# A change to a kernel

A Trainium2 kernel in Tile. Each change is traced through the code before it is run; then its result is given, and at the end why.

## The inputs

From the reference program:

~~~python
kernel_name = 'mk_seq_postln_d1_jaxref_r4_c9e7ab'
_drawn_inputs = setup_inputs
def setup_inputs(seed: int=0):
    np.random.seed(seed)
    _w = jnp.asarray
    def _L0_attn_setup():
        import jax, jax.numpy as jnp
        import numpy as np
        B, T, D_MODEL, D_STATE = (8, 512, 256, 64)
        key = jax.random.key(seed)
        ks = jax.random.split(key, 11)
        def lecun(k, shape):
            fan_in = shape[0]
            return jax.random.normal(k, shape, jnp.float32) / jnp.sqrt(jnp.float32(fan_in))
        return {'x': jax.random.normal(ks[0], (B, T, D_MODEL), jnp.float32), 'W_in': lecun(ks[1], (D_MODEL, D_STATE)), 'b_in': jnp.zeros((D_STATE,), jnp.float32), 'W_gate': lecun(ks[2], (D_MODEL, D_MODEL)), 'b_gate': jnp.zeros((D_MODEL,), jnp.float32), 'A': lecun(ks[3], (D_STATE, D_STATE)), 'Bm': lecun(ks[4], (D_STATE, D_STATE)), 'C': lecun(ks[5], (D_MODEL, D_STATE)), 'D': lecun(ks[6], (D_MODEL, D_STATE)), 'W_out': lecun(ks[7], (D_MODEL, D_MODEL)), 'b_out': jnp.zeros((D_MODEL,), jnp.float32)}
    _L0_attn_in = _L0_attn_setup()
    def _L0_ffn_setup():
        import jax, jax.numpy as jnp
        import numpy as np
        def _binarize(w):
            alpha = jax.lax.stop_gradient(jnp.mean(jnp.abs(w), axis=1, keepdims=True))
            bw = alpha * jnp.sign(w)
            return w + jax.lax.stop_gradient(bw - w)
        key = jax.random.key(seed)
        k1, k2, k3, k4, k5 = jax.random.split(key, 5)
        D, H = (256, 1024)
        x = jax.random.normal(k1, (64, 196, D), dtype=jnp.float32)
        w1 = jax.random.normal(k2, (H, D), dtype=jnp.float32) * 0.02
        b1 = jax.random.normal(k3, (H,), dtype=jnp.float32) * 0.02
        w2 = jax.random.normal(k4, (D, H), dtype=jnp.float32) * 0.02
        b2 = jax.random.normal(k5, (D,), dtype=jnp.float32) * 0.02
        return {'x': x, 'w1': w1, 'b1': b1, 'w2': w2, 'b2': b2}
    _L0_ffn_in = _L0_ffn_setup()
    _d = {'L0_attn_x': _L0_attn_in['x'], 'L0_attn_W_in': _L0_attn_in['W_in'], 'L0_attn_b_in': _L0_attn_in['b_in'], 'L0_attn_W_gate': _L0_attn_in['W_gate'], 'L0_attn_b_gate': _L0_attn_in['b_gate'], 'L0_attn_A': _L0_attn_in['A'], 'L0_attn_Bm': _L0_attn_in['Bm'], 'L0_attn_C': _L0_attn_in['C'], 'L0_attn_D': _L0_attn_in['D'], 'L0_attn_W_out': _L0_attn_in['W_out'], 'L0_attn_b_out': _L0_attn_in['b_out'], 'L0_ffn_w1': _L0_ffn_in['w1'], 'L0_ffn_b1': _L0_ffn_in['b1'], 'L0_ffn_w2': _L0_ffn_in['w2'], 'L0_ffn_b2': _L0_ffn_in['b2']}
    _x0 = _d['L0_attn_x']
    _d['L0_attn_x'] = jax.random.normal(jax.random.fold_in(jax.random.key(seed), 1), (2, 4096, 256), dtype=_x0.dtype)
    del _x0
    return _d
def setup_inputs(seed=0):
    import zlib
    import numpy as np
    out = dict(_drawn_inputs(seed))
    spreads = {'L0_attn_b_in': (0.0, 0.52), 'L0_attn_b_gate': (0.0, 0.727), 'L0_attn_b_out': (0.0, 0.1)}
    factors = {'L0_ffn_b1': 8.0, 'L0_ffn_b2': 2.923}
    for name, (base, spread) in spreads.items():
        noise = np.random.default_rng([zlib.crc32(name.encode()), seed]).standard_normal(out[name].shape)
        drawn = base * np.exp(spread * noise) if base else spread * noise
        out[name] = jnp.asarray(drawn.astype(out[name].dtype))
    for name, factor in factors.items():
        out[name] = (out[name] * factor).astype(out[name].dtype)
    return out
~~~

## The kernel

This version passes the check below.

~~~python
from contextlib import ExitStack
import concourse.bass as bass
import concourse.tile as tile
from concourse import mybir
from concourse._compat import with_exitstack
from concourse.masks import make_identity
FP = mybir.dt.float32
FR = mybir.dt.float32r
I32 = mybir.dt.int32
AF = mybir.ActivationFunctionType
ALU = mybir.AluOpType
AX = mybir.AxisListType
PSUM = bass.MemoryType.PSUM
P = 128
B, T, DM, S, H = 2, 4096, 256, 64, 1024
KD = DM // P
KH = H // P
SEG = 64
L = T // SEG
WARM = 48
N = 512
HN = N // 2
SPC = N // SEG
NC = L // SPC
TB = N // P
EPS = 1e-5
TOL = 2.0**-20
TGB = 9
XTB = 8
OB = 1
ROWS = (slice(0, S), slice(S, P))
@with_exitstack
def gated_recurrence_then_binary_ffn(
    ctx: ExitStack,
    tc: tile.TileContext,
    x: bass.AP,
    xT: bass.AP,
    W_in: bass.AP,
    b_in: bass.AP,
    W_gate: bass.AP,
    b_gate: bass.AP,
    AB: bass.AP,
    CD: bass.AP,
    W_out: bass.AP,
    b_out: bass.AP,
    w1: bass.AP,
    w1T: bass.AP,
    b1: bass.AP,
    w2T: bass.AP,
    b2: bass.AP,
    out: bass.AP,
):
    nc = tc.nc
    cp = ctx.enter_context(tc.tile_pool(name="const", bufs=1))
    xp = ctx.enter_context(tc.tile_pool(name="xin", bufs=2))
    wk = ctx.enter_context(tc.tile_pool(name="work", bufs=2))
    sm = ctx.enter_context(tc.tile_pool(name="small", bufs=4))
    p_s = ctx.enter_context(tc.tile_pool(name="p_s", bufs=1, space=PSUM))
    p_m = ctx.enter_context(tc.tile_pool(name="p_m", bufs=1, space=PSUM))
    p_1 = ctx.enter_context(tc.tile_pool(name="p_1", bufs=3, space=PSUM))
    p_2 = ctx.enter_context(tc.tile_pool(name="p_2", bufs=1, space=PSUM))
    st = [cp.tile([P, L + 1, SEG], FP, name=f"st{b}") for b in range(B)]
    h_of = [st[b][ROWS[b]] for b in range(B)]
    u_of = [st[b][ROWS[1 - b]] for b in range(B)]
    w_in = cp.tile([P, KD, S], FP, name="w_in")
    ab = cp.tile([P, B, S], FP, name="ab")
    cd = cp.tile([P, B, DM], FP, name="cd")
    w_gate = cp.tile([P, KD, DM], FP, name="w_gate")
    w_out = cp.tile([P, KD, DM], FP, name="w_out")
    sg1 = cp.tile([P, KD, H], FR, name="sg1")
    sg2 = cp.tile([P, KH, DM], FR, name="sg2")
    bin_c = cp.tile([P, 1], FP, name="bin_c")
    bg_c = cp.tile([P, KD], FP, name="bg_c")
    b1_c = cp.tile([P, KH], FP, name="b1_c")
    al1 = cp.tile([P, KH], FP, name="al1")
    al2 = wk.tile([P, 2, DM], FP, tag="y", name="al2", bufs=1)
    bo_r = cp.tile([P, DM], FP, name="bo_r")
    b2_r = cp.tile([P, DM], FP, name="b2_r")
    al2_r = cp.tile([P, DM], FP, name="al2_r")
    ident = cp.tile([P, P], FP, name="ident")
    ones = cp.tile([P, P], FP, name="ones")
    neg_half = cp.tile([P, TB], FP, name="neg_half")
    cnt = cp.tile([P, 2], FP, name="cnt")
    flag = cp.tile([1, 1], I32, name="flag")
    flag_f = cp.tile([1, 1], FP, name="flag_f")
    x_tiles = {}
    def load_xT(b, c):
        x_tiles[b, c] = xp.tile([P, KD, N], FP, tag="xt", name=f"xt{b}_{c}", bufs=XTB)
        nc.sync.dma_start(out=x_tiles[b, c], in_=xT[b, c])
    u_order = [(i + (L - WARM) // SPC) % NC for i in range(NC)]
    nc.scalar.dma_start(out=w_in, in_=W_in)
    for k in range(KD):
        for b in range(B):
            c = u_order[0]
            if k == 0:
                x_tiles[b, c] = xp.tile([P, KD, N], FP, tag="xt", name=f"xt{b}_{c}", bufs=XTB)
            nc.sync.dma_start(out=x_tiles[b, c][:, k, :], in_=xT[b, c][:, k, :])
    nc.scalar.dma_start(out=bin_c, in_=b_in)
    nc.scalar.dma_start(out=ab, in_=AB)
    nc.scalar.dma_start(out=bg_c, in_=b_gate)
    nc.scalar.dma_start(out=w_gate, in_=W_gate)
    for b in range(B):
        nc.gpsimd.memset(h_of[b][:, L - WARM, :], 0.0)
        nc.gpsimd.memset(h_of[b][:, 0, 0:1], 0.0)
    nc.gpsimd.memset(ones, 1.0)
    nc.gpsimd.memset(neg_half, -0.5)
    make_identity(nc, ident)
    nc.scalar.activation(flag_f, neg_half[0:1, 0:1], AF.Gelu)
    nc.vector.tensor_scalar(bg_c, bg_c, 0.5, None, ALU.mult)
    def u_chunk(c):
        ps = p_1.tile([P, N], FP, tag="h", name=f"ps_u{c}")
        for k in range(KD):
            for i in range(2):
                for b in range(B):
                    nc.tensor.matmul(
                        ps[ROWS[1 - b], bass.ts(i, HN)],
                        w_in[:, k, :],
                        x_tiles[b, c][:, k, bass.ts(i, HN)],
                        start=k == 0 and i == 0,
                        stop=k == KD - 1,
                        skip_group_check=True,
                    )
                if k == KD - 1 and i == 1:
                    for b in range(B):
                        r = ROWS[1 - b]
                        nc.vector.tensor_scalar(
                            u_of[b][:, bass.ts(c, SPC), :].rearrange("p j k -> p (j k)"),
                            ps[r, :],
                            bin_c[r, :],
                            None,
                            ALU.add,
                        )
                yield
    p_h = p_s.tile([P, SEG], FP, name="ps_s")
    def steps(j):
        for b in range(B):
            nc.tensor.matmul(
                p_h[ROWS[b], :], ab[:, b, :], st[b][:, j, :], start=True, stop=True
            )
        for b in range(B):
            nc.scalar.activation(h_of[b][:, j + 1, :], p_h[ROWS[b], :], AF.Tanh)
    def first_states():
        for b in range(B):
            nc.scalar.copy(h_of[b][:, 0, 1:SEG], h_of[b][:, L, 0 : SEG - 1])
    def compare():
        d = cp.tile([P, SEG - 1], FP, name="d")
        for b in range(B):
            r = ROWS[b]
            nc.vector.tensor_sub(d[r, :], h_of[b][:, L, 0 : SEG - 1], h_of[b][:, 0, 1:SEG])
        nc.vector.tensor_mul(d, d, d)
        nc.vector.tensor_scalar(d, d, TOL * TOL, None, ALU.is_le)
        nc.vector.tensor_reduce(cnt[:, 0:1], d, AX.X, ALU.add)
    def count():
        ps = p_1.tile([P, N], FP, tag="h", name="ps_cnt")
        nc.tensor.matmul(ps[0:1, 0:1], ones[:, 0:1], cnt[:, 0:1], start=True, stop=True)
        nc.vector.tensor_copy(flag, ps[0:1, 0:1])
    def load_weights():
        nc.sync.dma_start(out=cd, in_=CD)
        nc.sync.dma_start(out=w_out, in_=W_out)
        nc.sync.dma_start(out=bo_r, in_=b_out.partition_broadcast(P))
        nc.sync.dma_start(out=b2_r, in_=b2.partition_broadcast(P))
        nc.sync.dma_start(out=b1_c, in_=b1)
    def halve_weights():
        nc.vector.tensor_scalar(w_out, w_out, 0.5, None, ALU.mult)
        nc.vector.tensor_scalar(bo_r, bo_r, 0.5, None, ALU.mult)
    def signs(dst, src, nm):
        for i in range(2):
            neg = wk.tile([P, N], FP, tag="xlo", name=f"neg{nm}_{i}")
            nc.vector.tensor_scalar(neg, src[:, bass.ts(i, N)], 0.0, None, ALU.is_lt)
            nc.vector.scalar_tensor_tensor(
                dst[:, bass.ts(i, N)], src[:, bass.ts(i, N)], 0.0, neg, ALU.is_gt, ALU.subtract
            )
    w_tiles = {}
    def load_w(n):
        half = bass.ts(n % 2, KH // 2)
        if n < 2:
            t = wk.tile([P, H], FP, tag="h", name=f"w1t{n}")
            nc.sync.dma_start(out=t, in_=w1T[:, n, :])
            t2 = wk.tile([P, KH // 2, DM], FP, tag="xhi", name=f"w1n{n}")
            nc.sync.dma_start(out=t2, in_=w1[:, half, :])
            w_tiles[n] = t, t2
        else:
            t = wk.tile([P, KH // 2, DM], FP, tag="h", name=f"w2t{n}")
            nc.sync.dma_start(out=t, in_=w2T[:, half, :])
            w_tiles[n] = t, None
    def prepare_w(n):
        half = bass.ts(n % 2, KH // 2)
        t, t2 = w_tiles[n]
        if n < 2:
            nc.vector.tensor_reduce(al1[:, half], t2, AX.X, ALU.add, apply_absolute_value=True)
            nc.vector.tensor_scalar(al1[:, half], al1[:, half], 1.0 / DM, None, ALU.mult)
            signs(sg1[:, n, :], t, f"a{n}")
        else:
            nc.vector.tensor_reduce(
                al2[:, n % 2, :],
                t.rearrange("p j d -> p d j"),
                AX.X,
                ALU.add,
                apply_absolute_value=True,
            )
            signs(
                sg2[:, half, :].rearrange("p j d -> p (j d)"),
                t.rearrange("p j d -> p (j d)"),
                f"b{n}",
            )
    def mean_w2():
        ps = p_1.tile([P, N], FP, tag="h", name="ps_al2")
        for i in range(2):
            nc.tensor.matmul(ps[:, :DM], ones, al2[:, i, :], start=i == 0, stop=i == 1)
        nc.vector.tensor_scalar(al2_r, ps[:, :DM], 1.0 / H, None, ALU.mult)
        yield
    def stats(r, name, blocks=range(TB)):
        cut = slice(blocks[0], blocks[-1] + 1)
        bs = sm.tile([P, TB, 6], FP, tag="bs", name=f"bs_{name}")
        mv = sm.tile([P, TB, 2], FP, tag="mv", name=f"mv_{name}")
        rs = sm.tile([P, TB], FP, tag="rs", name=f"rs_{name}")
        for i in blocks:
            nc.vector.bn_stats(bs[:, i, :], r[:, i, :])
        for i in blocks:
            nc.vector.bn_aggr(mv[:, i, :], bs[:, i, :])
        nc.vector.tensor_scalar(rs[:, cut], mv[:, cut, 1], EPS, None, ALU.add)
        nc.gpsimd.tensor_tensor(rs[:, cut], rs[:, cut], neg_half[:, cut], ALU.pow)
        return mv, rs
    waiting = None
    def later(what, *args):
        if waiting is None:
            what(*args)
        else:
            waiting.append((what, args))
    class Chunk:
        def __init__(self, b, c, name, at=lambda a, b, c: a[b, c], x_tile=None):
            self.b, self.c, self.nm, self.at, self.xt = b, c, name, at, x_tile
        def load_x(self):
            self.xt = xp.tile([P, KD, N], FP, tag="xt", name=f"xt_{self.nm}", bufs=XTB)
            nc.sync.dma_start(out=self.xt, in_=self.at(xT, self.b, self.c))
        def load(self):
            b, c, nm = self.b, self.c, self.nm
            self.hu = xp.tile([P, N], FP, tag="hu", name=f"hu{nm}", bufs=3)
            for r, src in (
                (ROWS[b], h_of[b][:, bass.ds(c * SPC + 1, SPC), :]),
                (ROWS[1 - b], u_of[b][:, bass.ds(c * SPC, SPC), :]),
            ):
                nc.sync.dma_start(out=self.hu[r, :], in_=src.rearrange("p j k -> p (j k)"))
            self.xn = xp.tile([P, TB, DM], FP, tag="xn", name=f"xn{nm}", bufs=4)
            nc.sync.dma_start(out=self.xn, in_=self.at(x, b, c))
            nc.gpsimd.tensor_tensor(
                self.xn, self.xn, bo_r.unsqueeze(1).to_broadcast([P, TB, DM]), ALU.add
            )
        def gate(self):
            self.t = wk.tile([P, KD, N], FP, tag="tg", name=f"tg{self.nm}", bufs=TGB)
            for m in range(KD):
                ps = p_1.tile([P, N], FP, tag="h", name=f"ps_g{self.nm}_{m}")
                for k in range(KD):
                    for i in range(2):
                        nc.tensor.matmul(
                            ps[:, bass.ts(i, HN)],
                            w_gate[:, k, bass.ts(m, P)],
                            self.xt[:, k, bass.ts(i, HN)],
                            start=k == 0 and i == 0,
                            stop=k == KD - 1,
                            skip_group_check=True,
                        )
                        if k == KD - 1 and i == 1:
                            later(self.tanh, m, ps)
                        yield
        def tanh(self, m, ps):
            nc.scalar.activation(
                self.t[:, m, :], ps, AF.Tanh, bias=bg_c[:, m : m + 1], scale=0.5
            )
        def mix(self):
            nm, xt_ = self.nm, self.xt
            ps = p_m.tile([P, KD, N], FP, tag="m", name=f"ps_y{nm}")
            for m in range(KD):
                nc.tensor.matmul(
                    ps[:, m, :], cd[:, self.b, bass.ts(m, P)], self.hu, start=True, stop=True
                )
                if m < KD - 1:
                    yield
            d = wk.tile([P, KD, N], FP, tag="y", name=f"d{nm}", bufs=1)
            nc.vector.tensor_sub(d, ps, xt_)
            nc.vector.scalar_tensor_tensor(d, self.t, 1.0, d, ALU.add, ALU.mult)
            y = self.y = self.t
            nc.vector.scalar_tensor_tensor(y, xt_, 2.0, d, ALU.mult, ALU.add)
            yield
        def project(self, half, pool=p_m, tag="m"):
            nm = self.nm
            if half == 0:
                self.ps_z = pool.tile([P, TB, DM], FP, tag=tag, name=f"ps_z{nm}")
            last = (half + 1) * TB // 2 - 1
            for i in range(half * TB // 2, last + 1):
                for k in range(KD):
                    nc.tensor.matmul(
                        self.ps_z[:, i, :],
                        self.y[:, k, bass.ts(i, P)],
                        w_out[:, k, :],
                        start=k == 0,
                        stop=k == KD - 1,
                    )
                if i < last:
                    yield
            if half == 1:
                x1 = self.x1 = self.xn
                nc.vector.scalar_tensor_tensor(x1, self.xn, 2.0, self.ps_z, ALU.mult, ALU.add)
                self.st1 = stats(x1, f"a{nm}")
            yield
        def norm(self):
            mv, rs = self.st1
            nm = sm.tile([P, TB], FP, tag="nm", name=f"nm_{self.nm}")
            nc.vector.scalar_tensor_tensor(nm, mv[:, :, 0], -1.0, rs, ALU.mult, ALU.mult)
            for i in range(TB):
                r = self.x1[:, i, :]
                nc.scalar.activation(r, r, AF.Identity, bias=nm[:, i : i + 1], scale=rs[:, i : i + 1])
            yield
        def turn(self):
            nm = self.nm
            ps = p_m.tile([P, KD, N], FP, tag="m", name=f"ps_t{nm}")
            for k in range(KD):
                for i in range(TB):
                    nc.tensor.transpose(
                        ps[:, k, bass.ts(i, P)], self.x1[:, i, bass.ts(k, P)], ident
                    )
            self.hi = wk.tile([P, KD, N], FR, tag="xhi", name=f"xhi{nm}")
            self.lo = wk.tile([P, KD, N], FR, tag="xlo", name=f"xlo{nm}")
            nc.scalar.copy(self.hi, ps)
            nc.vector.tensor_sub(self.lo, ps, self.hi.bitcast(FP))
            nc.gpsimd.tensor_tensor(
                self.x1, self.x1, b2_r.unsqueeze(1).to_broadcast([P, TB, DM]), ALU.add
            )
            self.h = {}
            yield
        def up(self, g):
            nm = f"{self.nm}_{g}"
            h = wk.tile([P, 2, N], FP, tag="h", name=f"h{nm}")
            for i in range(2):
                j = 2 * g + i
                ps = p_1.tile([P, N], FP, tag="h", name=f"ps_h{nm}_{i}")
                for n, (k, part) in enumerate((k, p) for k in range(KD) for p in (self.hi, self.lo)):
                    nc.tensor.matmul(
                        ps,
                        sg1[:, k, bass.ts(j, P)],
                        part[:, k, :],
                        start=n == 0,
                        stop=n == 2 * KD - 1,
                    )
                nc.scalar.activation(
                    h[:, i, :],
                    ps,
                    AF.Gelu,
                    bias=b1_c[:, j : j + 1],
                    scale=al1[:, j : j + 1],
                )
                if i == 0:
                    yield
            hi = wk.tile([P, 2, N], FR, tag="hhi", name=f"hhi{nm}", bufs=3)
            nc.scalar.copy(hi, h)
            self.h[g] = h, hi
            yield
        def low(self, g):
            h, hi = self.h[g]
            lo = wk.tile([P, 2, N], FR, tag="hlo", name=f"hlo{self.nm}_{g}", bufs=3)
            nc.vector.tensor_sub(lo, h, hi.bitcast(FP))
            self.h[g] = hi, lo
            yield
        def down_part(self, j, tb):
            for part in self.h[j // 2]:
                nc.tensor.matmul(
                    self.ps_o[:, tb, :],
                    part[:, j % 2, bass.ts(tb, P)],
                    sg2[:, j, :],
                    start=j == 0 and part is self.h[j // 2][0] and tb % 2 == 0,
                    stop=j == KH - 1 and part is self.h[j // 2][1],
                    skip_group_check=True,
                )
        def scale(self, blocks=range(TB)):
            cut = slice(blocks[0], blocks[-1] + 1)
            self.o = wk.tile([P, TB, DM], FP, tag="o", name=f"o{self.nm}_{blocks[0]}", bufs=OB)
            row = al2_r.unsqueeze(1).to_broadcast([P, len(blocks), DM])
            nc.vector.tensor_tensor(self.o[:, cut, :], self.ps_o[:, cut, :], row, ALU.mult)
        def add(self, blocks=range(TB)):
            cut = slice(blocks[0], blocks[-1] + 1)
            nc.vector.tensor_add(self.x1[:, cut, :], self.x1[:, cut, :], self.o[:, cut, :])
            self.st2 = stats(self.x1, f"b{self.nm}_{blocks[0]}", blocks)
            yield
        def store(self, blocks=range(TB), of=None):
            cut = slice(blocks[0], blocks[-1] + 1)
            mv, rs = of or self.st2
            for i in blocks:
                r = self.x1[:, i, :]
                nc.vector.tensor_scalar(
                    r, r, mv[:, i, 0:1], rs[:, i : i + 1], ALU.subtract, ALU.mult
                )
            nc.sync.dma_start(
                out=self.at(out, self.b, self.c)[:, cut, :], in_=self.x1[:, cut, :]
            )
            yield
        def down(self, g):
            nm = self.nm
            if g == 0:
                self.ps_o = p_2.tile([P, TB, DM], FP, tag="o", name=f"ps_o{nm}")
            for i in range(2):
                for tb in range(TB):
                    self.down_part(2 * g + i, tb)
                if i == 0:
                    yield
            if g == KH // 2 - 1:
                self.scale()
            yield
        def down_end(self):
            for tb in range(TB):
                one = range(tb, tb + 1)
                for j in range(KH // 2, KH):
                    self.down_part(j, tb)
                self.scale(one)
                before = self.st2 if tb > 0 else None
                yield from self.add(one)
                if tb > 0:
                    yield from self.store(range(tb - 1, tb), before)
            yield from self.store(one)
        def redo(self):
            self.load_x()
            self.load()
            for what, n in (("gate", 0), ("mix", 0), ("project", 2), ("norm", 0), ("turn", 0)):
                for args in [(i,) for i in range(n)] or [()]:
                    for _ in getattr(self, what)(*args):
                        pass
            for g in range(KH // 2):
                for what in (self.up, self.low, self.down):
                    for _ in what(g):
                        pass
            for what in (self.add, self.store):
                for _ in what():
                    pass
    ch = [Chunk(b, c, f"{b}_{c}") for c in range(NC) for b in range(B)]
    COST = {"u": 430, "gate": 430, "mix": 860, "project": 860, "turn": 860, "up": 860, "down": 860}
    plan = [("warm", j) for j in range(L - WARM, L)] + [("main", j) for j in range(L)]
    done = 0
    since = 0
    have_u = set()
    def ready():
        return done < len(plan) and plan[done][1] // SPC in have_u
    def next_steps():
        nonlocal done
        kind, j = plan[done]
        if kind == "main" and j == 0:
            first_states()
        steps(j)
        done += 1
        if done == len(plan):
            compare()
        for what, args in waiting or ():
            what(*args)
        if waiting:
            waiting.clear()
    def emit(what, pieces, pace=2800):
        nonlocal since
        for _ in pieces:
            since += COST.get(what, 0)
            if since >= pace:
                since = min(since - pace, pace // 2)
                if ready():
                    next_steps()
    def do(i, what, *args, pace=2800):
        if not 0 <= i < len(ch):
            return
        if what == "load":
            need = WARM + (ch[i].c + 1) * SPC
            while done < need:
                next_steps()
            ch[i].load()
        elif what == "load_x":
            ch[i].load_x()
        else:
            emit(what, getattr(ch[i], what)(*args), pace)
    def do_u(c, pace):
        emit("u", u_chunk(c), pace)
        have_u.add(c)
    def do_gate(i, pace):
        ch[i].xt = ch[i].xt or x_tiles[ch[i].b, ch[i].c]
        emit("gate", ch[i].gate(), pace)
    def load_both(c):
        for b in range(B):
            load_xT(b, c)
    ET = mybir.EngineType
    with tc.manual_schedule(engines={ET.PE, ET.Activation, ET.DVE}):
        waiting = []
        load_both(3)
        do_u(2, 1 << 30)
        since = 0
        for n, (c, gates, load) in enumerate(
            [
                (3, (4,), (0,)),
                (4, (5,), (4, 5)),
                (5, (0,), (1,)),
                (6, (1,), (6,)),
                (7, (2,), (7,)),
                (0, (3,), ()),
                (1, (), ()),
            ]
        ):
            for m in load:
                load_both(m)
            if n == 1:
                load_weights()
            if 1 <= n < 5:
                load_w(n - 1)
            if n == 3:
                halve_weights()
            if 3 <= n < 7:
                prepare_w(n - 3)
            if n == 0:
                do_gate(gates[0], 583)
                do_u(c, 583)
            else:
                do_u(c, 583)
                for g in gates:
                    do_gate(g, 583)
        do(6, "load_x")
        do(7, "load_x")
        do(8, "load_x")
        do(0, "load")
        do(1, "load")
        do_gate(6, 583)
        emit("", mean_w2())
        do(0, "mix", pace=800)
        do_gate(7, 583)
        do(1, "mix", pace=800)
        do(0, "project", 0, pace=800)
        do(0, "project", 1, pace=800)
        do(1, "project", 0, p_2, "o", pace=800)
        do(1, "project", 1, pace=800)
        do_gate(8, 583)
        while waiting:
            next_steps()
        waiting = None
        do(0, "norm")
        do(2, "load")
        do(0, "turn", pace=800)
        for i in (4, 5):
            do(i, "load_x")
        for c in range(len(ch)):
            do(c + 6, "load_x")
            do(c, "up", 0)
            do(c, "low", 0)
            do(c - 1, "down", 2)
            do(c + 3, "load")
            do(c + 1, "norm")
            do(c + 2, "mix")
            do(c, "up", 1)
            do(c - 1, "down", 3)
            do(c + 1, "turn")
            do(c, "low", 1)
            do(c - 1, "add")
            if c >= 4:
                do(c + 5, "gate")
            do(c, "up", 2)
            do(c, "low", 2)
            do(c - 1, "store")
            do(c, "down", 0)
            do(c + 2, "project", 0)
            do(c, "up", 3)
            do(c, "down", 1)
            do(c, "low", 3)
            do(c + 2, "project", 1)
            if c == len(ch) - 4:
                count()
        do(len(ch) - 1, "down_end")
    hs = [cp.tile([P, L + 1], FP, name=f"hs{b}") for b in range(B)]
    met = nc.values_load(flag, min_val=0, max_val=B * S * (SEG - 1))
    with tc.If(met < B * S * (SEG - 1)):
        for b in range(B):
            nc.vector.memset(hs[b][ROWS[b], L : L + 1], 0.0)
        with tc.For_i(0, SEG, 1) as k:
            for b in range(B):
                nc.vector.tensor_copy(hs[b][ROWS[b], 0:1], hs[b][ROWS[b], L : L + 1])
                nc.vector.tensor_copy(
                    hs[b][ROWS[1 - b], 0:L].unsqueeze(2), u_of[b][:, 0:L, bass.ds(k, 1)]
                )
            for j in range(L):
                for b in range(B):
                    nc.tensor.matmul(
                        p_h[ROWS[b], 0:1], ab[:, b, :], hs[b][:, j : j + 1], start=True, stop=True
                    )
                for b in range(B):
                    nc.scalar.activation(hs[b][ROWS[b], j + 1 : j + 2], p_h[ROWS[b], 0:1], AF.Tanh)
            for b in range(B):
                nc.vector.tensor_copy(
                    h_of[b][:, 1 : L + 1, bass.ds(k, 1)], hs[b][ROWS[b], 1 : L + 1].unsqueeze(2)
                )
        for b in range(B):
            with tc.For_i(0, NC, 1) as c:
                again = Chunk(b, c, f"{b}_s", lambda a, b, c: a[b, bass.ds(c, 1)].squeeze(0))
                again.redo()
def kernel(**inputs):
    import numpy as np
    import concourse.bacc as bacc
    from concourse.bass_utils import run_bass_kernel_spmd
    v = {k.removeprefix("L0_"): np.asarray(a) for k, a in inputs.items()}
    rows = lambda a, n: np.ascontiguousarray(a.reshape(n, P, -1).transpose(1, 0, 2))
    both = lambda a, b: np.stack([np.concatenate([a, b], 0), np.concatenate([b, a], 0)], 1)
    xs = v["attn_x"].reshape(B, SEG, L, DM).transpose(0, 2, 1, 3).reshape(B, NC, N, DM)
    arrays = {
        "x": xs.reshape(B, NC, TB, P, DM).transpose(0, 1, 3, 2, 4),
        "xT": xs.reshape(B, NC, N, KD, P).transpose(0, 1, 4, 3, 2),
        "W_in": rows(v["attn_W_in"], KD),
        "b_in": np.concatenate([v["attn_b_in"]] * 2).reshape(P, 1),
        "W_gate": rows(v["attn_W_gate"], KD),
        "b_gate": v["attn_b_gate"].reshape(KD, P).T,
        "AB": both(v["attn_A"], v["attn_Bm"]),
        "CD": both(v["attn_C"].T, v["attn_D"].T),
        "W_out": rows(v["attn_W_out"], KD),
        "b_out": v["attn_b_out"],
        "w1": rows(v["ffn_w1"], KH),
        "w1T": rows(v["ffn_w1"].T, KD),
        "b1": v["ffn_b1"].reshape(KH, P).T,
        "w2T": rows(v["ffn_w2"].T, KH),
        "b2": v["ffn_b2"],
    }
    arrays = {f"in_{k}": np.ascontiguousarray(a) for k, a in arrays.items()}
    nc = bacc.Bacc("TRN2", target_bir_lowering=False, num_devices=1)
    args = [
        nc.dram_tensor(k, a.shape, mybir.dt.from_np(a.dtype), kind="ExternalInput").ap()
        for k, a in arrays.items()
    ]
    args.append(nc.dram_tensor("out_y", (B, NC, P, TB, DM), FP, kind="ExternalOutput").ap())
    with tile.TileContext(nc) as tc:
        gated_recurrence_then_binary_ffn(tc, *args)
    r = run_bass_kernel_spmd(nc, [arrays], core_ids=[0])
    y = r.results[0]["out_y"].transpose(0, 1, 3, 2, 4).reshape(B, L, SEG, DM)
    return np.ascontiguousarray(y.transpose(0, 2, 1, 3).reshape(B, T, DM))
~~~

## The check

Each version is built for the chip and then run in the instruction-level simulator with its race detector on. The run must end, and the outputs must be finite and agree with the reference within bounds. A version can fail by a data race, a semaphore race, a deadlock, NaN or inf, wrong values, a read of memory that it has not written, or a refusal by the build. The simulator fills memory that was never written with NaN and refuses most reads of bytes that still belong to an earlier tile. Tile gives a tile its slot at its first write; tiles of one tag take their slots in the order in which the code first writes them, while other ready work may be reordered; a deadlock over slots is found when the kernel is built.

## Change 1, to the kernel above

~~~diff
--- before.py
+++ after.py
@@ -73,7 +73,7 @@
     bg_c = cp.tile([P, KD], FP, name="bg_c")
     b1_c = cp.tile([P, KH], FP, name="b1_c")
     al1 = cp.tile([P, KH], FP, name="al1")
-    al2 = wk.tile([P, 2, DM], FP, tag="y", name="al2", bufs=1)
+    al2 = wk.tile([P, 2, DM], FP, tag="hlo", name="al2", bufs=3)
     bo_r = cp.tile([P, DM], FP, name="bo_r")
     b2_r = cp.tile([P, DM], FP, name="b2_r")
     al2_r = cp.tile([P, DM], FP, name="al2_r")
@@ -227,6 +227,9 @@
             what(*args)
         else:
             waiting.append((what, args))
+            if len(waiting) > 1:
+                what, args = waiting.pop(0)
+                what(*args)
     class Chunk:
         def __init__(self, b, c, name, at=lambda a, b, c: a[b, c], x_tile=None):
             self.b, self.c, self.nm, self.at, self.xt = b, c, name, at, x_tile
@@ -447,6 +450,9 @@
         done += 1
         if done == len(plan):
             compare()
+        if done == WARM + SPC:
+            for b in range(B):
+                ch[b].load()
         for what, args in waiting or ():
             what(*args)
         if waiting:
@@ -480,6 +486,7 @@
     def load_both(c):
         for b in range(B):
             load_xT(b, c)
+    EARLY = 500
     ET = mybir.EngineType
     with tc.manual_schedule(engines={ET.PE, ET.Activation, ET.DVE}):
         waiting = []
@@ -493,8 +500,8 @@
                 (5, (0,), (1,)),
                 (6, (1,), (6,)),
                 (7, (2,), (7,)),
-                (0, (3,), ()),
-                (1, (), ()),
+                (0, (), ()),
+                (1, (3,), ()),
             ]
         ):
             for m in load:
@@ -508,33 +515,31 @@
             if 3 <= n < 7:
                 prepare_w(n - 3)
             if n == 0:
-                do_gate(gates[0], 583)
-                do_u(c, 583)
+                do_gate(gates[0], EARLY)
+                do_u(c, EARLY)
             else:
-                do_u(c, 583)
+                do_u(c, EARLY)
                 for g in gates:
-                    do_gate(g, 583)
-        do(6, "load_x")
-        do(7, "load_x")
-        do(8, "load_x")
-        do(0, "load")
-        do(1, "load")
-        do_gate(6, 583)
-        emit("", mean_w2())
-        do(0, "mix", pace=800)
-        do_gate(7, 583)
-        do(1, "mix", pace=800)
-        do(0, "project", 0, pace=800)
-        do(0, "project", 1, pace=800)
-        do(1, "project", 0, p_2, "o", pace=800)
-        do(1, "project", 1, pace=800)
-        do_gate(8, 583)
+                    do_gate(g, EARLY)
+        for i in (6, 7, 8):
+            do(i, "load_x")
+        do_gate(6, EARLY)
+        assert done >= WARM + SPC
+        do(0, "mix", pace=850)
+        do_gate(7, 850)
+        do(1, "mix", pace=850)
+        do(0, "project", 0, p_2, "o", pace=850)
+        do(0, "project", 1, pace=850)
+        do(1, "project", 0, pace=850)
+        do(0, "norm")
+        do(1, "project", 1, pace=850)
+        do_gate(8, 850)
         while waiting:
             next_steps()
         waiting = None
-        do(0, "norm")
         do(2, "load")
-        do(0, "turn", pace=800)
+        do(0, "turn", pace=850)
+        emit("", mean_w2())
         for i in (4, 5):
             do(i, "load_x")
         for c in range(len(ch)):
~~~

### Trace

1. The diff, in order.
 - `al2` moves from tag "y" (one slot) to tag "hlo" (three slots), work pool.
 - `later` now runs the oldest deferred tanh once two are queued; this touches the p_1 "h" PSUM slots.
 - `next_steps` issues `ch[0].load()` and `ch[1].load()` when `done == WARM + SPC` (48+8=56); tags hu and xn.
 - `EARLY = 500` replaces 583, so steps are issued more densely.
 - Gate 3 moves from the n=5 row to the n=6 row.
 - The explicit loads are replaced by an assertion. Chunk 0 projects into p_2 "o" and chunk 1 into p_m "m". `norm(0)` moves before `project(1,1)`, `mean_w2` moves after `turn(0)`, and 800 becomes 850.

2. `al2` is first written by the `tensor_reduce` in `prepare_w(2)` (n=5), then in `prepare_w(3)` (n=6). It is [128,2,256] fp32, 2 KiB per partition; an hlo tile [P,2,N] is 4 KiB, and a tag takes the largest size, so no space is added. fp32 and float32r already share "xhi" and "xlo", so mixing dtypes in a tag is not new.
 Is al2 overwritten before `mean_w2` reads it? It is the first tile of hlo. The next are `low(0,0)`, `low(0,1)` and `low(0,2)`, all written after `mean_w2` in program order. Even a fourth request for its slot finds the read already issued, and all three slots rotate forward.

3. Tag "y" previously held `al2`, and `mean_w2` stood before `mix(0)`. Now the first "y" tile is `d0_0` of `mix(0)`, with nothing ahead of it. `al2_r` is written by `mean_w2` after `turn(0)` and first read by `scale()` in `down(3)` of chunk 0, issued in trip c=1. The writer precedes the reader.

4. `later`: `waiting` is only read and mutated, so no local-binding error arises. `what, args = waiting.pop(0)` rebinds parameters after they were appended. The popped tanh has its matmuls issued already on the tensor queue.
 Could p_1 lock up? At most one tanh stays deferred. A gate's m=1 completion pops m=0's tanh before the next p_1 tile is written. With one slot held, two remain, and `u_chunk` tiles are drained by the vector adds issued with them. A new p_1 matmul therefore never needs a tanh that sits behind it. The cap lowers the number held compared with the unbounded list.

5. Assertion and readiness, by counting. Each u or gate piece costs 430; on reaching 500, `since = min(since - 500, 250)`. From 250 the run is 680 step, 610 step, 540 step, 470 none, 900 step, so four steps per five pieces.
 - Gate 4 from 0: steps at pieces 2,3,4,5,7,8; done=6, since=180.
 - u3: done=8; its fourth piece reaches 900 but plan[8] is j=24, chunk 3, not yet in `have_u`, so no step; since=250.
 - n=1, 12 pieces: done=18, since=110. n=2: done=27, since 470, one tanh left waiting.
 - n=3: its first piece steps (900) and flushes; done=37, since=180. n=4: done=47, since=40.
 - n=5, u0 only: one step to 48; the next entry is main 0, chunk 0, not in `have_u` until the end; since=110.
 - n=6, u1: 540 steps (with `first_states`), then two more, done=51. Gate 3: 52,53,none,54,55,56,57,none.
 The count passes 56 inside gate 3, and gate 6 brings it to 64. So `assert done >= WARM + SPC` holds with 8 to spare, and both loads happen once.

6. What do the early loads read? `ch[b].load()` for c=0 takes states `c*SPC+1` to 8, written by main steps j=0..7; step 7 is the 56th and its `steps(j)` precedes the load. `u_of` blocks 0..7 come from u0 at n=5. `bo_r` is loaded at n=1 and halved at n=3, before the GpSimd add. Slots: hu tiles 0 and 1 of three, xn 0 and 1 of four. `do(2,"load")` needs done 64, which is met.
 Could these DMAs on the sync queue block the later `load_x(6)` in a cycle? They wait on steps already ahead of gate 6 in tensor and scalar order, so no cycle forms.

7. xt slots with gate 3 moved: the chunk-1 tiles are loaded at n=2 and kept until mixes 2 and 3 anyway. Live then: chunk 0 (2), chunk 1 (2), and loads 6, 7, 8, making 7 of 8; the u6 and u7 tiles have been read by n=4. By `load_x(4)` and `load_x(5)` the mixes of chunks 0 and 1 are issued. The tg order remains 4,5,0,1,2,3,6,7,8, nine tiles in `TGB = 9`.

8. PSUM: p_s 1 bank, p_m 2, p_1 3, p_2 2, total 8, unchanged. Order on TensorE: `mix(0)` p_m, `mix(1)` p_m, `project(0)` p_2, `project(1)` p_m, `turn(0)` p_m. Each reuse of p_m follows a vector read issued earlier: the `tensor_sub` of mix, then the `scalar_tensor_tensor` of `project(1,1)`. The p_2 tile is drained in `project(0,1)`, well before `ps_o` of chunk 0.
 Within ps_z, each 256-column block runs k=0 then k=1 before the next start. The Trainium skill's PSUM page says a start clears the bank's bits, not its data, so finished blocks survive.

9. `norm(0)` before `project(1,1)`: it reads `st1`, set in `project(0,1)`, whose vector statistics and GpSimd `pow` depend only on earlier work. It rewrites `x1` of chunk 0, which `project(1,1)` does not touch. `turn(0)` comes later. ScalarE waits there on work that nothing behind it feeds, so no cycle.

10. Tail: `while waiting: next_steps()` runs at most once, since a step flushes the list; all u chunks are present, and the plan of 112 entries is far from used up. `waiting = None` then makes later gates act at once. `since` carries over harmlessly. Any main steps still remaining would be forced by `do(c + 3, "load")`, needing 112 by c=11, ahead of `count()` at c=12. The halved weights, `cd` and `b2_r` keep their earlier writers.

11. Weighing: no operand form is new. The riskiest access is the load fired inside `next_steps`, closed by `done += 1` after `steps(j)` and by the readiness test on `have_u`. The next riskiest is the assertion, closed by the count of 56 reached during gate 3. No fault is found; the forecast is a pass.

Verdict before the run: it passes the check (chance of passing: 90 in 100).

### Result

The version passed the check.

## Why change 1 passed

A near version deadlocked:

~~~text
DeadlockException: Deadlock detected!
Tile xn0_2_1089 (needed by I-1090, InstDMACopy from kernel.py::248) is waiting for a slot of tag 'xn' of pool 'xin' (bufs=4); all of that tag's slots are held by xn0_0_597, xn0_1_835, xn1_0_603, xn1_1_886.
Tile d0_0_667 (needed by I-668, InstTensorTensor from kernel.py::283) is waiting for a slot of tag 'y' of pool 'work' (bufs=1); all of that tag's slots are held by al2_92.
Tile hu0_2_1086 (needed by I-1088, InstDMACopy from kernel.py::246) is waiting for a slot of tag 'hu' of pool 'xin' (bufs=3); all of that tag's slots are held by hu0_1_832, hu1_0_600, hu1_1_883.
[cut]
~~~

From that version to this one:

~~~diff
--- before.py
+++ after.py
@@ -74,5 +74,5 @@
     b1_c = cp.tile([P, KH], FP, name="b1_c")
     al1 = cp.tile([P, KH], FP, name="al1")
-    al2 = wk.tile([P, 2, DM], FP, tag="y", name="al2", bufs=1)
+    al2 = wk.tile([P, 2, DM], FP, tag="hlo", name="al2", bufs=3)
     bo_r = cp.tile([P, DM], FP, name="bo_r")
     b2_r = cp.tile([P, DM], FP, name="b2_r")
~~~

The easiest place to break was the lifetime of `al2`. `prepare_w(2)` and `prepare_w(3)` write it, and its only reader is the matmul in `mean_w2`, which this version issues after `do(0, "turn", pace=850)`. The engines `ET.PE`, `ET.Activation` and `ET.DVE` are under `tc.manual_schedule`, so that matmul stays behind `mix` and `project`.

The near version kept `al2` in tag "y" with `bufs=1`, and its message names the pair: `d0_0_667` waits for the "y" slot held by `al2_92`. The DVE subtraction in `mix(0)` could not write `d`, so `self.y` (the tile `self.t`) never got its mixed values, `project(0)` had no operand, and the TensorE stream never reached `mean_w2`, the only reader that would release `al2`. The waits of xn0_2_1089 and hu0_2_1086 are likely downstream of that.

The line `al2 = wk.tile([P, 2, DM], FP, tag="hlo", name="al2", bufs=3)` breaks the cycle. `d` of `mix(0)` now finds "y" empty, and "hlo" gets its next tile only in `low(0, 0)`, after `mean_w2`. The fourth "hlo" tile, in `low(0, 2)`, is the first that needs `al2`'s slot.

In the starting kernel `al2` also sat in "y", but `emit("", mean_w2())` stood before `do(0, "mix", pace=800)`. The rule comes from the message and the code: a slot is freed only after its tile's last access, here the read in `mean_w2`.

The trace in hindsight. The forecast was right. Steps 2 and 3 decided it: `mean_w2` moved past `mix(0)`, "y" has nothing ahead of `d`, and "hlo" is next written after `mean_w2`. Step 2 asked about overwriting rather than a slot cycle, though its order closes both, and step 11 ranked the early load as the riskiest place instead. The step counts 6, 8, 18, 27, 37, 47, 48, 51, 57 and 64 recompute, as do the 112 plan entries and the eight PSUM banks. Step 1 is wrong on one point: `EARLY` does not replace every 583, since gates 7 and 8 go from 583 to 850 and so issue steps less densely; this touches no count. None rested on left-out lines. The pass settles that the assertion holds, that the xt and tg slots suffice and that the early loads work in the simulator; it settles nothing about the chip.

To carry over. When a read is moved later in a manually ordered kernel, check which tiles of the same tag are first written between the old and the new place of the read. With one buffer, any such tile closes a cycle when an instruction issued ahead of the read on the read's own manually ordered engine needs it, directly or through another engine's result.
